# A change to a kernel

A Trainium2 kernel in Tile for eight cores. Each change is traced through the code before it is run; then its result is given, and at the end why.

## The inputs

From the reference program:

~~~python
kernel_name = 'mk_seq_preln_d1_jaxref_r8_93c2b7'
_drawn_inputs = setup_float32
def setup_float32(seed: int=0):
    np.random.seed(seed)
    _w = jnp.asarray
    def _L0_attn_setup():
        import jax, jax.numpy as jnp
        import numpy as np
        B, T, D = (2, 256, 128)
        H, DH = (16, 64)
        BASE = 10000.0
        def _rotate_half(u):
            u1, u2 = (u[..., :u.shape[-1] // 2], u[..., u.shape[-1] // 2:])
            return jnp.concatenate((-u2, u1), axis=-1)
        def _rope_cos_sin(seq_len, dim, dtype):
            inv_freq = 1.0 / BASE ** (jnp.arange(0, dim, 2, dtype=jnp.float32) / dim)
            t = jnp.arange(seq_len, dtype=jnp.float32)
            freqs = jnp.einsum('i,j->ij', t, inv_freq)
            emb = jnp.concatenate((freqs, freqs), axis=-1)
            return (emb.astype(dtype), jnp.cos(emb).astype(dtype), jnp.sin(emb).astype(dtype))
        key = jax.random.key(0)
        k1, k2, k3 = jax.random.split(key, 3)
        x = jax.random.normal(k1, (B, T, D), dtype=jnp.float32)
        qkv_w = jax.random.normal(k2, (3 * H * DH, D), dtype=jnp.float32) * np.sqrt(2.0 / (3 * H * DH))
        out_w = jax.random.normal(k3, (D, H * DH), dtype=jnp.float32) * np.sqrt(2.0 / D)
        return {'x': x, 'qkv_w': qkv_w, 'out_w': out_w}
    _L0_attn_in = _L0_attn_setup()
    def _L0_ffn_setup():
        import jax, jax.numpy as jnp
        import numpy as np
        CAPACITY_FACTOR = 1.25
        key = jax.random.key(0)
        ks = jax.random.split(key, 6)
        B, S, H, E = (4, 512, 128, 8)
        scale = 1.0 / np.sqrt(H)
        return {'tokens': jax.random.normal(ks[0], (B, S, H), dtype=jnp.float32), 'gate_w': jax.random.normal(ks[1], (E, H), dtype=jnp.float32) * scale, 'w1': jax.random.normal(ks[2], (E, H, H), dtype=jnp.float32) * scale, 'b1': jax.random.normal(ks[3], (E, H), dtype=jnp.float32) * 0.01, 'w2': jax.random.normal(ks[4], (E, H, H), dtype=jnp.float32) * scale, 'b2': jax.random.normal(ks[5], (E, H), dtype=jnp.float32) * 0.01}
    _L0_ffn_in = _L0_ffn_setup()
    _d = {'L0_attn_x': _L0_attn_in['x'], 'L0_attn_qkv_w': _L0_attn_in['qkv_w'], 'L0_attn_out_w': _L0_attn_in['out_w'], 'L0_ffn_gate_w': _L0_ffn_in['gate_w'], 'L0_ffn_w1': _L0_ffn_in['w1'], 'L0_ffn_b1': _L0_ffn_in['b1'], 'L0_ffn_w2': _L0_ffn_in['w2'], 'L0_ffn_b2': _L0_ffn_in['b2']}
    _x0 = _d['L0_attn_x']
    _d['L0_attn_x'] = jax.random.normal(jax.random.fold_in(jax.random.key(0), 1), (2, 1024, 128), dtype=_x0.dtype)
    del _x0
    return _d
def setup_float32(seed=0):
    import zlib
    import numpy as np
    out = dict(_drawn_inputs(seed))
    spreads = {}
    factors = {}
    for name, (base, spread) in spreads.items():
        noise = np.random.default_rng([zlib.crc32(name.encode()), seed]).standard_normal(out[name].shape)
        drawn = base * np.exp(spread * noise) if base else spread * noise
        out[name] = jnp.asarray(drawn.astype(out[name].dtype))
    for name, factor in factors.items():
        out[name] = (out[name] * factor).astype(out[name].dtype)
    return out
def setup_inputs():
    return {k: jnp.asarray(v).astype(jnp.bfloat16) for k, v in setup_float32(0).items()}
~~~

## The kernel

This version passes the check below. Lines that stand in the diff are not repeated here, as marked.

~~~python
import numpy as np
import ml_dtypes
import concourse.bass as bass
import concourse.tile as tile
from concourse import mybir
BF = mybir.dt.bfloat16
F32 = mybir.dt.float32
I32 = mybir.dt.int32
ALU = mybir.AluOpType
ACTF = mybir.ActivationFunctionType
AX = mybir.AxisListType
P = 128
T = 1024
CH = 512
NCH = 2
GROUPS = [list(range(8))]
LIM = 1.0e15
CAP = 320.0
CHUNKS = [(0, 512, 128), (512, 384, 96), (896, 128, 0)]
def input_shard_spec():
    return {
        "L0_attn_x": ("core_a", None, None),
        "L0_attn_out_w": (None, ("core_b", "hbm")),
    }
def _rope_tables():
    dh = 64
    inv = 1.0 / 10000.0 ** (np.arange(0, dh, 2, dtype=np.float32) / dh)
    f = np.outer(np.arange(T, dtype=np.float32), inv).astype(np.float32)
    e = np.concatenate([f, f], axis=1)
    cos, sin = np.cos(e).T, np.sin(e).T
    sin = np.concatenate([-sin[:32], sin[32:]], axis=0)
    cos = np.concatenate([cos, cos], axis=0)
    sin = np.concatenate([sin, sin], axis=0)
    out = np.zeros((NCH, P, 2, CH), np.float32)
    for c in range(NCH):
        out[c, :, 0] = cos[:, c * CH:(c + 1) * CH]
        out[c, :, 1] = sin[:, c * CH:(c + 1) * CH]
    return out.astype(ml_dtypes.bfloat16)
def kernel(tc, ins, outs):
    nc = tc.nc
    x_d = ins["L0_attn_x"]
    w_d = ins["L0_attn_qkv_w"]
    ow_d = ins["L0_attn_out_w"]
    gw_d = ins["L0_ffn_gate_w"]
    out = outs[0]
    cs_d = nc.inline_tensor(_rope_tables(), name="rope_cs")
    sel = np.zeros((8, P, 2), np.float32)
    for r in range(8):
        sel[r, :, r // 4] = 1.0
    sel_d = nc.inline_tensor(sel, name="bsel")
    with tc.sbuf_pool(name="const", bufs=1) as cp, tc.sbuf_pool(name="work", bufs=1) as wp, \
            tc.psum_pool(name="ps", bufs=1) as pp:
        def big(name, dt=F32):
            return pp.tile([P, 2, CH] if dt == F32 else [P, 2048], dt, name=name, tag="S", bufs=3)
        xr = cp.tile([P, 8, P], BF, name="xr")
        nc.sync.dma_start(out=xr[:, 0:4], in_=x_d[0, 0:512].rearrange("(t p) d -> p t d", p=P))
        hg_s = nc.scalar.snap(nc.scalar.partition_id() % 4)
        wt = cp.tile([P, 3, 256], BF, name="wt")
        nc.scalar.dma_start(out=wt[:], in_=w_d.rearrange("(s g p h) d -> g p s (h d)", s=3, g=4, p=P, h=2)[bass.ds(hg_s, 1)].rearrange("g p s e -> p (g s) e"))
        cs = cp.tile([P, NCH, 2, CH], BF, name="cs")
        nc.sync.dma_start(out=cs[:, 0], in_=cs_d[0])
        nc.sync.dma_start(out=xr[:, 4:8], in_=x_d[0, 512:1024].rearrange("(t p) d -> p t d", p=P))
        pid_y = nc.sync.partition_id()
        hg_y = nc.sync.snap(pid_y % 4)
        pid_y = nc.sync.snap(pid_y)
        ow = cp.tile([P, 256], BF, name="ow")
        nc.sync.dma_start(out=ow[:], in_=ow_d[:, :])
        nc.sync.dma_start(out=cs[:, 1], in_=cs_d[1])
        gw = cp.tile([8, P], BF, name="gw")
        nc.sync.dma_start(out=gw[:], in_=gw_d[:, :])
        bs = cp.tile([P, 2], F32, name="bs")
        nc.sync.dma_start(out=bs[:], in_=sel_d[bass.ds(pid_y, 1)].rearrange("o p t -> p (o t)"))
        xo = []
        for k, (q0, n, m) in enumerate(CHUNKS[:2]):
# ... lines 75 to 122 stand in the diff
            for i in range(4):
# ... lines 124 to 158 stand in the diff
            o, i = va[c][:, :, :, 0:64], ps[:].rearrange("p i (h d) -> p i h d", h=4)
            if c == 0:
# ... lines 161 to 233 stand in the diff
        xg = []
        def outproj(k):
            q0, n, m = CHUNKS[k]
            m_ = m or P
            ps = [pp.tile([P, 2, 136], F32, name=f"op{k}{b}", tag="S", bufs=3) for b in range(2 if m else 1)]
            for i in range(4 if m else 1):
                o = ps[i // 2][0:m_, i % 2]
                for p in range(2):
                    lt = OT[p][k][:, i * m_:(i + 1) * m_]
                    nc.tensor.matmul(o[:, :], lt, oT[:, p, 0:136], start=(p == 0), stop=False, skip_group_check=True)
                    nc.tensor.matmul(o[:, 128:136], lt, oT[:, p, 136:144], start=False, stop=(p == 1), skip_group_check=True)
            if m:
                for b, e in enumerate((nc.scalar.copy, nc.vector.tensor_copy)):
                    e(snd[k][:, 2 * b:2 * b + 2, 0:64].bitcast(BF), ps[b][0:m_, :, 0:128])
                    e(snd[k][:, 2 * b:2 * b + 2, 64:72], ps[b][0:m_, :, 128:136])
                nc.gpsimd.tensor_copy(snd[k][:, 4:8], snd[k][:, 0:4])
                pat = dict(rearrange="R P S F -> S P R F")
                src = snd[k][:]
# ... lines 252 to 259 stand in the diff
                inc = cc.remote_dma_broadcast_einops(rx[k][:], src, remote_sem=cc.sems[0], **pat)
                cc.wait_inc(cc.sems[0], inc, acquire=[rx[k][:]])
        x1 = [cp.tile([m, P], BF, name=f"x1{k}") for k, (q0, n, m) in enumerate(CHUNKS[:2])]
        allx = [cp.tile([m, 8, P], BF, name=f"allx{k}") for k, (q0, n, m) in enumerate(CHUNKS[:2])]
        oh = [cp.tile([m, 8], BF, name=f"oh{k}") for k, (q0, n, m) in enumerate(CHUNKS[:2])]
        hv = nc.vector.snap((nc.vector.partition_id() // 4) * 4)
        def top2(dst, lg, tg, m):
            m8 = wp.tile([m, 8], F32, name=f"m8{tg}")
            nc.vector.max(m8[:], lg)
            nc.vector.tensor_scalar(dst, lg, m8[:, 1:2], None, ALU.is_ge)
        def finish(k):
            q0, n, m = CHUNKS[k]
            xp = big(f"xp{k}")
            nc.tensor.matmul(xp[0:m, 0, 0:P], idb[0:m, 0:m], xo[k][:], start=True, stop=False)
            for r in range(8):
                nc.tensor.matmul(xp[0:m, 0, 0:P], idm[0:m, r // 4, 0:m], rx[k][:, r, 0:64].bitcast(BF), start=False, stop=(r == 7))
            nc.vector.tensor_copy(x1[k][:], xp[0:m, 0, 0:P])
            with tc.collective(replica_groups=GROUPS, shared_outs=[allx[k][:]], sems=1) as cc:
                inc = cc.remote_dma_broadcast_einops(allx[k][:], x1[k][:], remote_sem=cc.sems[0], repeat="R P F -> S P R F")
                cc.wait_inc(cc.sems[0], inc, acquire=[allx[k][:]])
            for b in range(2):
                nc.sync.dma_start(out=out[b, q0:q0 + n].rearrange("(g p) d -> p g d", p=m), in_=allx[k][:, 4 * b:4 * b + 4])
            lg = wp.tile([m, 8], F32, name=f"lg{k}")
# ... lines 283 to 328 stand in the diff
            xoT = wp.tile([P, P], BF, name=f"xoT{tg}")
            nc.vector.tensor_copy(xoT[:, 0:m], tp[:, 0:m])
            ps = big(f"xgp{tg}")
            for i in range(2):
                nc.tensor.matmul(ps[0:m, 0, 0:8], xoT[:, 0:m], gT[:, i], start=(i == 0), stop=(i == 1))
# ... lines 334 to 348 stand in the diff
            m = CHUNKS[k][2]
            nc.tensor.matmul(cps[0:1, 0, 0:8], ones[0:m, 0:1], oh[k][:], start=(k == 0), stop=(k == 1))
        cnt = cp.tile([1, 8], F32, name="cnt")
        nc.vector.tensor_copy(cnt[:], cps[0:1, 0, 0:8])
        cnta = cp.tile([1, 8, 8], F32, name="cnta")
# ... lines 354 to 361 stand in the diff
        xp = big("xpl")
        for b in range(2):
            nc.tensor.matmul(xp[:, 0, b * P:(b + 1) * P], idb[:], xlast[:, 4 * b], start=True, stop=False)
            for r in range(4):
                nc.tensor.matmul(xp[:, 0, b * P:(b + 1) * P], idb[:], rx[2][:, 4 * b + r, 0:64].bitcast(BF), start=False, stop=(r == 3))
        xl1 = cp.tile([P, 2, P], BF, name="xl1")
        nc.scalar.copy(xl1[:], xp[:, 0, 0:256].rearrange("p (b d) -> p b d", b=2))
# ... lines 369 to 386 stand in the diff
        nc.vector.tensor_scalar(redo[:], tmn[:], 0.0, None, ALU.is_lt)
~~~

## The check

Each version is built for the chip and then run in the instruction-level simulator with its race detector on. The run must end, and the outputs must be finite and agree with the reference within bounds. A version can fail by a data race, a semaphore race, a deadlock, NaN or inf, wrong values, a read of memory that it has not written, or a refusal by the build. The simulator fills memory that was never written with NaN and refuses most reads of bytes that still belong to an earlier tile. Tile gives a tile its slot at its first write; tiles of one tag take their slots in the order in which the code first writes them, while other ready work may be reordered; a deadlock over slots is found when the kernel is built. The race detector takes semaphore waits and drains, with what follows from them, as order. Queue order serves between TensorE's matmuls and transposes, except in the row-tile case below; on another engine it does not order a compute instruction's write after an earlier compute instruction's read, whatever the distance. It also counts as data races, when nothing orders them, two engines on one PSUM bank and 32-partition quadrant, reads included; two matmuls from different row tiles of one tiling mode into one bank and quadrant; and two Pool instructions in which different Q7 cores both read or both write the same 16 partitions, the cores being counted from each operand's start partition. A wait on an engine's compute instruction covers its earlier compute instructions. Most reads of SBUF or PSUM bytes last written under another tensor's name are refused, padding included.

## Change 1, to the kernel above

~~~diff
--- before.py
+++ after.py
@@ -75,48 +75,47 @@
             t = cp.tile([m, P], BF, name=f"xo{k}")
             nc.sync.dma_start(out=t[:], in_=x_d[0, q0:q0 + n].rearrange("(g p) d -> g p d", p=m)[bass.ds(hg_y, 1)].rearrange("g p d -> p (g d)"))
             xo.append(t)
+        nc.scalar.preload_act_table_set("natural_log_exp_and_others")
+        idb = cp.tile([P, P], BF, name="idb")
+        nc.gpsimd.memset(idb[:], 1.0)
+        nc.gpsimd.affine_select(out=idb[:], in_=idb[:], pattern=[[1, P]], compare_op=ALU.is_equal, fill=0.0, base=0, channel_multiplier=-1)
         wz = cp.tile([P, CH], BF, name="wz")
         nc.vector.memset(wz[:].bitcast(F32), 0.0)
         epst = cp.tile([P, 1], F32, name="epst")
         nc.vector.memset(epst[:], 1e-5)
-        lnd = cp.tile([P, 1], F32, name="lnd")
-        nc.scalar.activation(lnd[:], epst[:], ACTF.Ln)
-        idb = cp.tile([P, P], BF, name="idb")
-        nc.gpsimd.memset(idb[:], 1.0)
-        nc.gpsimd.affine_select(out=idb[:], in_=idb[:], pattern=[[1, P]], compare_op=ALU.is_equal, fill=0.0, base=0, channel_multiplier=-1)
+        idr = cp.tile([P, P], BF, name="idr")
+        iv, rv_ = idb[:].rearrange("p (g u c) -> p g u c", u=2, c=16), idr[:].rearrange("p (g u c) -> p g u c", u=2, c=16)
+        nc.vector.tensor_copy(rv_[:, :, 0], iv[:, :, 1])
+        nc.vector.tensor_copy(rv_[:, :, 1], iv[:, :, 0])
         wrm = big("wrm")
         for i in range(6):
             nc.tensor.matmul(wrm[:, 0], wz[:, 0:P], wz[:], start=True, stop=True)
-        qz = [[cp.tile([P, 2, CH], BF, name=f"qz{p}{c}") for c in range(NCH)] for p in range(2)]
+        qm = [[cp.tile([P, 2, CH], BF, name=f"qm{p}{c}") for c in range(NCH)] for p in range(2)]
         kt = [[cp.tile([P, CH], BF, name=f"kt{p}{c}") for c in range(NCH)] for p in range(2)]
         va = [cp.tile([P, 4, 4, 65], BF, name=f"va{c}") for c in range(NCH)]
-        for c in range(NCH):
-            for p in range(2):
-                e = nc.vector if c == 0 else nc.gpsimd
-                e.memset(qz[p][c][64:128, 0, :].bitcast(F32), 0.0)
-                e.memset(qz[p][c][0:64, 1, :].bitcast(F32), 0.0)
-        for c in range(NCH):
-            nc.gpsimd.memset(va[c][:, :, :, 64:65], 1.0)
         ones = cp.tile([P, 2], BF, name="ones")
-        nc.gpsimd.memset(ones[:, 0:1], 1.0)
-        nc.gpsimd.memset(ones[:, 1:2], -1.0)
         idm = cp.tile([P, 2, P], BF, name="idm")
-        wps = big("wps", BF)
-        for i in range(6):
-            nc.tensor.transpose(wps[:, i * P:(i + 1) * P], wt[:, i // 2, (i % 2) * P:(i % 2 + 1) * P], idb[:])
+        rcs = cp.tile([P, 3, 16], F32, name="rcs")
         wT = cp.tile([P, 3, 256], BF, name="wT")
-        nc.scalar.copy(wT[:, 0:2].rearrange("d s (p h) -> d s h p", h=2), wps[:, 0:512].rearrange("d (s h p) -> d s h p", s=2, h=2))
-        nc.scalar.copy(wT[:, 2:3].rearrange("d s (p h) -> d s h p", h=2), wps[:, 512:768].rearrange("d (s h p) -> d s h p", s=1, h=2))
         wR = cp.tile([P, 2, 256], BF, name="wR")
-        src = wT[:, 0:2, :].rearrange("d s (h u c) -> d (s h) u c", u=2, c=32)
-        dst = wR[:].rearrange("d s (h u c) -> d (s h) u c", u=2, c=32)
-        nc.gpsimd.tensor_copy(dst[:, :, 0, :], src[:, :, 1, :])
-        nc.gpsimd.tensor_copy(dst[:, :, 1, :], src[:, :, 0, :])
+        def weights():
+            wps = big("wps", BF)
+            wrp = big("wrp")
+            for i in range(4):
+                nc.tensor.transpose(wps[:, i * P:(i + 1) * P], wt[:, i // 2, (i % 2) * P:(i % 2 + 1) * P], idb[:])
+            for i in range(4):
+                nc.tensor.matmul(wrp[:, 0, i * P:(i + 1) * P], wt[:, i // 2, (i % 2) * P:(i % 2 + 1) * P], idr[:], start=True, stop=True)
+            for i in range(4, 6):
+                nc.tensor.transpose(wps[:, 1024 + (i - 4) * P:1024 + (i - 3) * P], wt[:, i // 2, (i % 2) * P:(i % 2 + 1) * P], idb[:])
+            nc.scalar.copy(wT[:, 0:2].rearrange("d s (p h) -> d s h p", h=2), wps[:, 0:512].rearrange("d (s h p) -> d s h p", s=2, h=2))
+            nc.vector.tensor_copy(wR[:].rearrange("d s (p h) -> d s h p", h=2), wrp[:, 0].rearrange("d (s h p) -> d s h p", s=2, h=2))
+            nc.scalar.copy(wT[:, 2:3].rearrange("d s (p h) -> d s h p", h=2), wps[:, 1024:1280].rearrange("d (s h p) -> d s h p", s=1, h=2))
         xT = [cp.tile([P, CH], BF, name=f"xT{c}") for c in range(NCH)]
         def norm(c):
             st = wp.tile([P, 4, 6], F32, name=f"st{c}")
             mv = wp.tile([P, 4, 2], F32, name=f"mv{c}")
             rs = wp.tile([P, 4], F32, name=f"rs{c}")
+            nm = wp.tile([P, 4], F32, name=f"nm{c}")
             xl = wp.tile([P, 4, P], BF, name=f"xl{c}")
             for i in range(4):
                 nc.vector.bn_stats(st[:, i], xr[:, 4 * c + i])
@@ -124,35 +123,31 @@
                 nc.vector.bn_aggr(mv[:, i], st[:, i])
             nc.scalar.activation(rs[:], mv[:, :, 1], ACTF.Ln, bias=epst[:])
             nc.scalar.activation(rs[:], rs[:], ACTF.Exp, scale=-0.5)
+            if c == 0:
+                nc.vector.scalar_tensor_tensor(nm[:], mv[:, :, 0], -1.0, rs[:], ALU.mult, ALU.mult)
             tp = big(f"tp{c}", BF)
-            for i in range(4):
-                e = nc.vector if (i % 2 == 0 and c == 0) else nc.gpsimd
-                e.tensor_scalar(xl[:, i], xr[:, 4 * c + i], mv[:, i, 0:1], rs[:, i:i + 1], ALU.subtract, ALU.mult)
+            for i in (0, 2, 1, 3):
+                if c == 0 and i >= 2:
+                    nc.scalar.activation(xl[:, i], xr[:, 4 * c + i], ACTF.Identity, bias=nm[:, i:i + 1], scale=rs[:, i:i + 1])
+                else:
+                    e = nc.vector if c == 0 else nc.gpsimd
+                    e.tensor_scalar(xl[:, i], xr[:, 4 * c + i], mv[:, i, 0:1], rs[:, i:i + 1], ALU.subtract, ALU.mult)
                 nc.tensor.transpose(tp[:, i * P:(i + 1) * P], xl[:, i], idb[:])
-            if c == 0:
-                nc.scalar.copy(xT[c][:], tp[:, 0:CH])
-            else:
-                nc.vector.tensor_copy(xT[c][:], tp[:, 0:CH])
-        def qk(c, p):
-            for s in (1, 0):
-                ps = big(f"pj{c}{p}{s}")
-                nc.tensor.matmul(ps[:, 0], wT[:, s, p * P:(p + 1) * P], xT[c][:], start=True, stop=True)
-                nc.tensor.matmul(ps[:, 1], wR[:, s, p * P:(p + 1) * P], xT[c][:], start=True, stop=True)
-                m = wp.tile([P, 2, CH], BF, name=f"m{c}{p}{s}", tag="m", bufs=4)
-                if c == 0 and p == 0 and s == 1:
-                    r = wp.tile([P, 2, CH], BF, name="rawk")
-                    nc.scalar.copy(r[:], ps[:])
-                    nc.gpsimd.tensor_tensor(m[:, 0], r[:, 0], cs[:, c, 0], ALU.mult)
-                    nc.vector.tensor_tensor(m[:, 1], r[:, 1], cs[:, c, 1], ALU.mult)
-                else:
-                    nc.vector.tensor_tensor(m[:], ps[:], cs[:, c], ALU.mult)
-                e = nc.vector if c == 0 and p == 0 else nc.gpsimd
-                if s == 0:
-                    e.tensor_tensor(qz[p][c][0:64, 0], m[0:64, 0], m[0:64, 1], ALU.add)
-                    e.tensor_tensor(qz[p][c][64:128, 1], m[64:128, 0], m[64:128, 1], ALU.add)
-                else:
-                    e.tensor_tensor(kt[p][c][:], m[:, 0], m[:, 1], ALU.add)
+            nc.vector.tensor_copy(xT[c][:], tp[:, 0:CH])
+        def proj(c, p, s):
+            ps = big(f"pj{c}{p}{s}")
+            nc.tensor.matmul(ps[:, 0], wT[:, s, p * P:(p + 1) * P], xT[c][:], start=True, stop=True)
+            nc.tensor.matmul(ps[:, 1], wR[:, s, p * P:(p + 1) * P], xT[c][:], start=True, stop=True)
+            m = qm[p][c] if s == 0 else wp.tile([P, 2, CH], BF, name=f"m{c}{p}", tag="m", bufs=2)
+            src = ps
+            if c == 0 and s == 0:
+                src = wp.tile([P, 2, CH], BF, name=f"raw{c}{p}", tag="raw", bufs=2)
+                nc.scalar.copy(src[:], ps[:])
+            nc.vector.tensor_tensor(m[:], src[:], cs[:, c], ALU.mult)
+            if s == 1:
+                nc.vector.tensor_tensor(kt[p][c][:], m[:, 0], m[:, 1], ALU.add)
         def vproj(c):
+            nc.gpsimd.memset(va[c][:, :, :, 64:65], 1.0)
             ps = pp.tile([P, 4, 256], F32, name=f"pv{c}", tag="S", bufs=3)
             for i in range(4):
                 nc.tensor.matmul(ps[:, i], xT[c][:, i * P:(i + 1) * P], wT[:, 2], start=True, stop=True)
@@ -161,73 +156,82 @@
                 nc.scalar.copy(o, i)
             else:
                 nc.vector.tensor_copy(o, i)
-        dmx = cp.tile([P, 3, 2, 16], F32, name="dmx")
-        nc.gpsimd.memset(dmx[:], 1.0)
         OT = [[cp.tile([P, n], BF, name=f"OT{p}{k}") for k, (q0, n, m) in enumerate(CHUNKS)] for p in range(2)]
-        def attend(k, heads):
-            q0, n, _ = CHUNKS[k]
-            nt = n // P
-            t0 = q0 // P
-            c, off = q0 // CH, q0 % CH
-            nh = len(heads)
-            tg = f"{k}{heads[0]}"
-            per = 1 if nh * nt * 65 <= 512 else nh
-            accs = [pp.tile([P, nh // per, nt, 65], F32, name=f"acc{tg}{b}", tag="acc", bufs=2) for b in range(per)]
-            hb = nh // per
-            nk = t0 + nt
-            jj = 2 if nh * n * 2 <= 1024 else 1
-            for j0 in range(0, nk, jj):
-                i0 = max(0, j0 - t0) if jj == 1 else 0
+        class Attend:
+            def __init__(self, k, heads):
+                self.k, self.heads = k, heads
+                q0, n, _ = CHUNKS[k]
+                self.n, self.nt, self.t0 = n, n // P, q0 // P
+                self.c, self.off = q0 // CH, q0 % CH
+                nh = self.nh = len(heads)
+                self.tg = f"{k}{heads[0]}"
+                self.per = 1 if nh * self.nt * 65 <= 512 else nh
+                self.hb = nh // self.per
+                self.accs = None
+                self.nk = self.t0 + self.nt
+                self.jj = 2 if k == 2 else 1
+            def step(self, j0):
+                n, nt, t0, c, off, nh, heads, hb, tg = self.n, self.nt, self.t0, self.c, self.off, self.nh, self.heads, self.hb, self.tg
+                if self.accs is None:
+                    self.accs = [pp.tile([P, hb, nt, 65], F32, name=f"acc{tg}{b}", tag="acc", bufs=2) for b in range(self.per)]
                 ps = big(f"s{tg}{j0}")
-                pt = wp.tile([P, 2, CH], BF, name=f"p{tg}{j0}", tag="pt", bufs=4)
-                if jj == 1:
-                    psv, ptv = ps[:].unsqueeze(1), pt[:].unsqueeze(1)
-                    psv = [ps[:, h, 0:n] for h in range(nh)]
-                    ptv = [pt[:, h, 0:n] for h in range(nh)]
-                    for a, h in enumerate(heads):
-                        nc.tensor.matmul(ps[:, a, i0 * P:n], kt[h // 2][j0 // 4][:, (j0 % 4) * P:(j0 % 4 + 1) * P],
-                                         qz[h // 2][c][:, h % 2, off + i0 * P:off + n], start=True, stop=True)
-                    nc.scalar.activation(pt[:, 0:nh, i0 * P:n], ps[:, 0:nh, i0 * P:n], ACTF.Exp, scale=0.125)
+                pt = wp.tile([P, 2, CH], BF, name=f"p{tg}{j0}", tag="pt", bufs=6)
+                i0 = max(0, j0 - t0) if self.jj == 1 else 0
+                blk = {}
+                for jx in range(self.jj):
+                    j = j0 + jx
+                    for pr in range(nh // 2):
+                        w0 = (jx * 2 + pr) * P if self.jj == 2 else i0 * P
+                        w1 = w0 + P if self.jj == 2 else n
+                        for u in range(2):
+                            for a in range(2):
+                                h = heads[2 * pr + a]
+                                r0 = 64 * a
+                                nc.tensor.matmul(ps[:, a, w0:w1], kt[h // 2][j // 4][r0:r0 + 64, (j % 4) * P:(j % 4 + 1) * P],
+                                                 qm[h // 2][c][r0:r0 + 64, u, off + i0 * P:off + n], start=(u == 0), stop=(u == 1))
+                        for a in range(2):
+                            for i in range(i0, nt):
+                                b0 = w0 + (i - i0) * P
+                                blk[jx, 2 * pr + a, i] = pt[:, a, b0:b0 + P]
+                if self.jj == 2:
+                    nc.scalar.activation(pt[:], ps[:], ACTF.Exp, scale=0.125)
                 else:
-                    assert n == P
-                    for jx in range(2):
-                        j = j0 + jx
-                        for a, h in enumerate(heads):
-                            nc.tensor.matmul(ps[:, jx, a * P:(a + 1) * P], kt[h // 2][j // 4][:, (j % 4) * P:(j % 4 + 1) * P],
-                                             qz[h // 2][c][:, h % 2, off:off + n], start=True, stop=True)
-                    nc.scalar.activation(pt[:, :, 0:nh * P], ps[:, :, 0:nh * P], ACTF.Exp, scale=0.125)
-                for jx in range(jj):
+                    nc.scalar.activation(pt[:, :, i0 * P:n], ps[:, :, i0 * P:n], ACTF.Exp, scale=0.125)
+                for jx in range(self.jj):
                     j = j0 + jx
                     if j >= t0:
-                        if jj == 1:
-                            dg = pt[:, 0:nh, i0 * P:(i0 + 1) * P]
+                        if self.jj == 1:
+                            dg, pat = pt[:, :, i0 * P:(i0 + 1) * P], [[0, 2], [1, P]]
                         else:
-                            dg = pt[:, jx, 0:nh * P].rearrange("p (h q) -> p h q", q=P)
-                        nc.gpsimd.affine_select(out=dg, in_=dg, pattern=[[0, nh], [1, P]], compare_op=ALU.is_ge,
+                            dg, pat = pt[:, :, jx * 256:jx * 256 + 256].rearrange("p a (b q) -> p a b q", q=P), [[0, 2], [0, 2], [1, P]]
+                        nc.gpsimd.affine_select(out=dg, in_=dg, pattern=pat, compare_op=ALU.is_ge,
                                                 fill=0.0, base=0, channel_multiplier=-1)
-                    for a, h in enumerate(heads):
-                        for i in range(max(0, j - t0), nt):
-                            lt = pt[:, a, i * P:(i + 1) * P] if jj == 1 else pt[:, jx, a * P:(a + 1) * P]
-                            nc.tensor.matmul(accs[a // hb][:, a % hb, i, :], lt, va[j // 4][:, j % 4, h, :],
+                    for i in range(max(0, j - t0), nt):
+                        for a, h in enumerate(heads):
+                            nc.tensor.matmul(self.accs[a // hb][:, a % hb, i, :], blk[jx, a, i], va[j // 4][:, j % 4, h, :],
                                              start=(j == 0 and i == 0 and a % hb == 0), stop=(j == t0 + i), skip_group_check=True)
-            rc = wp.tile([P, nh, nt], F32, name=f"rc{tg}")
-            o = wp.tile([P, nt, nh, 64], BF, name=f"o{tg}")
-            for b in range(per):
-                nc.vector.reciprocal(rc[:, b * hb:(b + 1) * hb].unsqueeze(3), accs[b][:, :, :, 64:65])
-                nc.vector.tensor_tensor(o[:, :, b * hb:(b + 1) * hb, :].rearrange("p i h d -> p h i d"), accs[b][:, :, :, 0:64],
-                                        rc[:, b * hb:(b + 1) * hb].unsqueeze(3).to_broadcast([P, hb, nt, 64]), ALU.mult)
-                fl = dmx[:, k, :, (heads[0] + b * hb) * nt:(heads[0] + (b + 1) * hb) * nt].rearrange("p t (h i) -> p t h i", i=nt)
-                nc.vector.tensor_copy(fl[:, 0].unsqueeze(3), accs[b][:, :, :, 64:65])
-                nc.gpsimd.tensor_copy(fl[:, 1], rc[:, b * hb:(b + 1) * hb])
-            for pr in range(nh // 2):
-                p = heads[2 * pr] // 2
-                tp = big(f"ot{tg}{pr}", BF)
-                for i in range(nt):
-                    nc.tensor.transpose(tp[:, i * P:(i + 1) * P], o[:, i, 2 * pr:2 * pr + 2].rearrange("p h d -> p (h d)"), idb[:])
-                if k == 2 and pr == 1:
-                    nc.scalar.copy(OT[p][k][:], tp[:, 0:n])
-                else:
-                    nc.vector.tensor_copy(OT[p][k][:], tp[:, 0:n])
+            def steps(self):
+                return [lambda j=j: self.step(j) for j in range(0, self.nk, self.jj)]
+            def fin(self):
+                k, n, nt, nh, heads, hb, tg = self.k, self.n, self.nt, self.nh, self.heads, self.hb, self.tg
+                o = wp.tile([P, nt, nh, 64], BF, name=f"o{tg}")
+                for b, acc in enumerate(self.accs):
+                    rc = rcs[:, k, (heads[0] + b * hb) * nt:(heads[0] + (b + 1) * hb) * nt].rearrange("p (h i) -> p h i", i=nt).unsqueeze(3)
+                    nc.vector.reciprocal(rc, acc[:, :, :, 64:65])
+                    nc.vector.tensor_tensor(o[:, :, b * hb:(b + 1) * hb, :].rearrange("p i h d -> p h i d"), acc[:, :, :, 0:64],
+                                            rc.to_broadcast([P, hb, nt, 64]), ALU.mult)
+                for pr in range(nh // 2):
+                    p = heads[2 * pr] // 2
+                    tp = big(f"ot{tg}{pr}", BF)
+                    for i in range(nt):
+                        nc.tensor.transpose(tp[:, i * P:(i + 1) * P], o[:, i, 2 * pr:2 * pr + 2].rearrange("p h d -> p (h d)"), idb[:])
+                    if k == 2 and pr == 1:
+                        nc.scalar.copy(OT[p][k][:], tp[:, 0:n])
+                    else:
+                        nc.vector.tensor_copy(OT[p][k][:], tp[:, 0:n])
+        def run(*lists):
+            for f in [f for l in lists for f in l]:
+                f()
         SW = [72, 72, 80]
         snd = [cp.tile([m or P, 8 if m else 1, w], F32, name=f"snd{k}") for k, ((q0, n, m), w) in enumerate(zip(CHUNKS, SW))]
         rx = [cp.tile([m or P, 8, w], F32, name=f"rx{k}") for k, ((q0, n, m), w) in enumerate(zip(CHUNKS, SW))]
@@ -252,8 +256,13 @@
             else:
                 nc.scalar.copy(snd[k][:, 0, 0:64].bitcast(BF), ps[0][:, 0, 0:128])
                 nc.scalar.copy(snd[k][:, 0, 64:72], ps[0][:, 0, 128:136])
-                nc.gpsimd.memset(snd[k][:, 0, 73:80], 0.0)
-                nc.vector.reduce_max(snd[k][:, 0, 72:73], dmx[:].rearrange("p a b c -> p (a b c)"), axis=AX.X)
+                nc.gpsimd.memset(snd[k][:, 0, 74:80], 0.0)
+                rf = rcs[:].rearrange("p a b -> p (a b)")[:, 0:36]
+                mm = wp.tile([P, 2], F32, name="mm")
+                nc.vector.tensor_reduce(mm[:, 0:1], rf, axis=AX.X, op=ALU.max)
+                nc.vector.tensor_reduce(mm[:, 1:2], rf, axis=AX.X, op=ALU.min)
+                nc.vector.tensor_scalar(snd[k][:, 0, 72:73], mm[:, 0:1], LIM, None, ALU.is_gt)
+                nc.vector.tensor_scalar(snd[k][:, 0, 73:74], mm[:, 1:2], 1.0 / LIM, None, ALU.is_lt)
                 pat = dict(repeat="R P F -> S P R F")
                 src = snd[k][:, 0]
             with tc.collective(replica_groups=GROUPS, shared_outs=[rx[k][:]], sems=1) as cc:
@@ -283,46 +292,38 @@
             nc.vector.tensor_reduce(lg[:], rx[k][:, bass.ds(hv, 4), 64:72].rearrange("p r e -> p e r"), axis=AX.X, op=ALU.add)
             nc.vector.tensor_tensor(lg[:], lg[:], xg[k][:], ALU.add)
             top2(oh[k][:], lg[:], k, m)
-        norm(0)
-        qk(0, 0)
-        vproj(0)
-        qk(0, 1)
-        attend(0, [0, 1])
-        norm(1)
-        gsum = wp.tile([8, 1], F32, name="gsum")
-        gwf = wp.tile([8, P], F32, name="gwf")
-        nc.gpsimd.tensor_scalar(gwf[:], gw[:], 1.0 / P, None, ALU.mult)
-        nc.vector.reduce_sum(gsum[:], gwf[:], axis=AX.X)
-        nc.gpsimd.tensor_scalar(gwf[:], gw[:], gsum[:], None, ALU.subtract)
-        g2 = wp.tile([8, 2, P], BF, name="g2")
-        nc.gpsimd.tensor_copy(g2[:, 0], gwf[:])
-        nc.gpsimd.tensor_tensor(g2[:, 1], gwf[:], g2[:, 0], ALU.subtract)
-        wps2 = big("wps2", BF)
-        for i in range(2):
-            nc.tensor.transpose(wps2[:, i * P:(i + 1) * P], ow[:, i * P:(i + 1) * P], idb[:])
-            nc.tensor.transpose(wps2[:, 256 + i * 8:264 + i * 8], g2[:, i], idb[0:8, 0:8])
+        gT = cp.tile([P, 2, 8], BF, name="gT")
         oT = cp.tile([P, 2, 144], BF, name="oT")
-        gT = cp.tile([P, 2, 8], BF, name="gT")
-        nc.vector.tensor_copy(oT[:, :, 0:128], wps2[:, 0:256].rearrange("p (a b) -> p a b", b=P))
-        nc.vector.tensor_copy(gT[:], wps2[:, 256:272].rearrange("p (a b) -> p a b", b=8))
-        gps = big("gps")
-        for p in range(2):
+        xlast = cp.tile([P, 8, P], BF, name="xlast")
+        def gate_rows():
+            gsum = wp.tile([8, 1], F32, name="gsum")
+            gwf = wp.tile([8, P], F32, name="gwf")
+            g2 = wp.tile([8, 2, P], BF, name="g2")
+            nc.vector.reduce_sum(gsum[:], gw[:], axis=AX.X)
+            nc.vector.tensor_scalar(gsum[:], gsum[:], 1.0 / P, None, ALU.mult)
+            nc.vector.tensor_scalar(gwf[:], gw[:], gsum[:], None, ALU.subtract)
+            nc.vector.tensor_copy(g2[:, 0], gwf[:])
+            nc.vector.tensor_tensor(g2[:, 1], gwf[:], g2[:, 0], ALU.subtract)
+            nc.gpsimd.memset(ones[:, 0:1], 1.0)
+            nc.gpsimd.memset(ones[:, 1:2], -1.0)
+            for b in range(2):
+                nc.gpsimd.tensor_scalar(idm[:, b], idb[:], bs[:, b:b + 1], None, ALU.mult)
+            return g2
+        def out_weights(g2):
+            wps2 = big("wps2", BF)
             for i in range(2):
-                nc.tensor.matmul(gps[:, 0, p * 8:p * 8 + 8], ow[:, p * P:(p + 1) * P], gT[:, i], start=(i == 0), stop=(i == 1))
-        gwo = wp.tile([P, 2, 8], F32, name="gwo")
-        nc.vector.tensor_copy(gwo[:], gps[:, 0, 0:16].rearrange("p (a b) -> p a b", b=8))
-        nc.gpsimd.tensor_copy(oT[:, :, 128:136], gwo[:])
-        nc.gpsimd.tensor_tensor(oT[:, :, 136:144], gwo[:], oT[:, :, 128:136], ALU.subtract)
-        for b in range(2):
-            nc.gpsimd.tensor_scalar(idm[:, b], idb[:], bs[:, b:b + 1], None, ALU.mult)
-        qk(1, 0)
-        attend(0, [2, 3])
-        vproj(1)
-        qk(1, 1)
-        xlast = cp.tile([P, 8, P], BF, name="xlast")
-        with tc.collective(replica_groups=GROUPS, shared_outs=[xlast[:]], sems=1) as cc:
-            inc = cc.remote_dma_broadcast_einops(xlast[:], xr[:, 7], remote_sem=cc.sems[0], repeat="R P F -> S P R F")
-            cc.wait_inc(cc.sems[0], inc, acquire=[xlast[:]])
+                nc.tensor.transpose(wps2[:, i * P:(i + 1) * P], ow[:, i * P:(i + 1) * P], idb[:])
+                nc.tensor.transpose(wps2[:, 256 + i * 8:264 + i * 8], g2[:, i], idb[0:8, 0:8])
+            nc.vector.tensor_copy(gT[:], wps2[:, 256:272].rearrange("p (a b) -> p a b", b=8))
+            nc.vector.tensor_copy(oT[:, :, 0:128], wps2[:, 0:256].rearrange("p (a b) -> p a b", b=P))
+            gps = big("gps")
+            for p in range(2):
+                for i in range(2):
+                    nc.tensor.matmul(gps[:, 0, p * 8:p * 8 + 8], ow[:, p * P:(p + 1) * P], gT[:, i], start=(i == 0), stop=(i == 1))
+            gwo = wp.tile([P, 2, 8], F32, name="gwo")
+            nc.vector.tensor_copy(gwo[:], gps[:, 0, 0:16].rearrange("p (a b) -> p a b", b=8))
+            nc.vector.tensor_copy(oT[:, :, 128:136], gwo[:])
+            nc.vector.tensor_tensor(oT[:, :, 136:144], gwo[:], oT[:, :, 128:136], ALU.subtract)
         def xgate(tg, rows, m):
             tp = big(f"xgt{tg}", BF)
             nc.tensor.transpose(tp[:, 0:m], rows, idb[0:m, 0:m])
@@ -334,15 +335,61 @@
             t = cp.tile([m, 8], F32, name=f"xg{tg}")
             nc.vector.tensor_copy(t[:], ps[0:m, 0, 0:8])
             return t
+        A = {(k, h): Attend(k, [h, h + 1]) for k in (0, 1) for h in (0, 2)}
+        A[2] = Attend(2, [0, 1, 2, 3])
+        weights()
+        norm(0)
+        proj(0, 0, 1)
+        proj(0, 0, 0)
+        vproj(0)
+        proj(0, 1, 0)
+        a = A[0, 0].steps()
+        run(a[0:1])
+        proj(0, 1, 1)
+        run(a[1:4])
+        norm(1)
+        A[0, 0].fin()
+        a = A[0, 2].steps()
+        run(a[0:1])
+        proj(1, 0, 0)
+        run(a[1:3])
+        proj(1, 0, 1)
+        run(a[3:4])
+        a = A[1, 0].steps()
+        run(a[0:1])
+        A[0, 2].fin()
+        run(a[1:2])
+        vproj(1)
+        g2 = gate_rows()
+        run(a[2:3])
+        out_weights(g2)
+        run(a[3:4])
         outproj(0)
-        attend(1, [0, 1])
-        for k in range(2):
-            xg.append(xgate(k, xo[k][:], CHUNKS[k][2]))
+        run(a[4:5])
+        proj(1, 1, 0)
+        run(a[5:7])
+        proj(1, 1, 1)
+        A[1, 0].fin()
+        with tc.collective(replica_groups=GROUPS, shared_outs=[xlast[:]], sems=1) as cc:
+            inc = cc.remote_dma_broadcast_einops(xlast[:], xr[:, 7], remote_sem=cc.sems[0], repeat="R P F -> S P R F")
+            cc.wait_inc(cc.sems[0], inc, acquire=[xlast[:]])
+        a = A[1, 2].steps()
+        run(a[0:1])
+        xg.append(xgate(0, xo[0][:], CHUNKS[0][2]))
+        run(a[1:2])
+        xg.append(xgate(1, xo[1][:], CHUNKS[1][2]))
+        run(a[2:4])
+        finish(0)
+        run(a[4:7])
+        A[1, 2].fin()
+        a = A[2].steps()
+        run(a[0:1])
+        outproj(1)
+        run(a[1:2])
         xgl = [xgate(f"l{b}", xlast[:, 4 * b], P) for b in range(2)]
-        finish(0)
-        attend(1, [2, 3])
-        outproj(1)
-        attend(2, [0, 1, 2, 3])
+        run(a[2:4])
+        A[2].fin()
+        outproj(2)
         finish(1)
         cps = big("cps")
         for k in range(2):
@@ -354,8 +401,7 @@
         with tc.collective(replica_groups=GROUPS, shared_outs=[cnta[:]], sems=1) as cc:
             inc = cc.remote_dma_broadcast_einops(cnta[:], cnt[:], remote_sem=cc.sems[0], repeat="R P F -> S P R F")
             cc.wait_inc(cc.sems[0], inc, acquire=[cnta[:]])
-        outproj(2)
-        prev = cp.tile([1, 16], F32, name="prev")
+        prev = cp.tile([1, 40], F32, name="prev")
         nc.vector.memset(prev[:], 0.5)
         nc.vector.tensor_reduce(prev[:, 0:8], cnta[:].rearrange("p r e -> p e r"), axis=AX.X, op=ALU.add)
         nc.vector.tensor_scalar(prev[:, 0:8], prev[:, 0:8], CAP + 0.5, None, ALU.subtract)
@@ -369,18 +415,16 @@
         nc.sync.dma_start(out=out[:, 896:1024].rearrange("b p d -> p b d"), in_=xl1[:])
         ohl = cp.tile([P, 2, 8], BF, name="ohl")
         lgl = wp.tile([P, 2, 8], F32, name="lgl")
-        flg = cp.tile([P, 8], BF, name="flg")
         for b in range(2):
             nc.vector.tensor_reduce(lgl[:, b], rx[2][:, 4 * b:4 * b + 4, 64:72].rearrange("p r e -> p e r"), axis=AX.X, op=ALU.add)
             nc.vector.tensor_tensor(lgl[:, b], lgl[:, b], xgl[b][:], ALU.add)
             top2(ohl[:, b], lgl[:, b], f"l{b}", P)
-        nc.vector.tensor_scalar(flg[:].unsqueeze(2), rx[2][:, :, 72:73], LIM, None, ALU.is_gt)
         cpl = big("cpl")
-        nc.tensor.matmul(cpl[0:1, 0, 8:16], ones[:, 1:2], flg[:], start=True, stop=True)
+        nc.tensor.matmul(cpl[0:1, 0, 8:40], ones[:, 1:2], rx[2][:, :, 72:74].bitcast(BF), start=True, stop=True)
         for b in range(2):
             nc.tensor.matmul(cpl[0:1, 0, 0:8], ones[:, 0:1], ohl[:, b], start=(b == 0), stop=(b == 1))
-        tot = wp.tile([1, 16], F32, name="tot")
-        nc.vector.tensor_tensor(tot[:], cpl[0:1, 0, 0:16], prev[:], ALU.add)
+        tot = wp.tile([1, 40], F32, name="tot")
+        nc.vector.tensor_tensor(tot[:], cpl[0:1, 0, 0:40], prev[:], ALU.add)
         tmn = wp.tile([1, 1], F32, name="tmn")
         nc.vector.tensor_reduce(tmn[:], tot[:], axis=AX.X, op=ALU.min)
         redo = cp.tile([1, 1], I32, name="redo")
~~~

### Trace

1. Hunks in order.
   - Head: `preload_act_table_set` replaces the `lnd` Ln; `idb` moves up; `idr` is new.
   - Operands: `qz` (zero-padded, memset) becomes `qm` with no memset. `rcs` [P,3,16] F32 is new. `weights()` builds `wT` from `wps` and `wR` from `wrp` (tag S).
   - `norm` adds `nm` and ACT Identity; `proj` uses tags m (2) and raw (2); the `va` ones column moves into `vproj`.
   - `Attend` replaces `attend`: 64-row score matmuls, tags acc (2), S (3), pt (6); `fin` writes `rcs`. The `dmx` memset and its copies go.
   - `outproj(2)`: `snd` columns 72 and 73 come from the max and min of `rf`.
   - `gate_rows`, `out_weights` and a new interleaving of steps; the `xlast` collective and `outproj(2)` move.
   - Tail: `prev` and `tot` grow to 40, `flg` goes, and one matmul takes the flags bitcast to BF.

2. Does `wR` still hold the rotated halves? Weight row e = 2p + h, so swapping 32-wide halves in e swaps 16-wide halves in p. `idr` column n equals `idb` column n^16, so the matmul gives out[d, n] = wt[n^16, d], and the same "(p h)" rearrange stores it. Four outputs of 128 F32 columns fill `wrp` bank 0 exactly (512). Each has `start=True` and none accumulates. The V transposes go to bf16 column 1024, byte 2048, which is bank 1. The rotation is correct.

3. Scores: q·k = Σ k·(q cos) + Σ k·(q_rot sin). `qm` holds the two products in index u, and the u loop sums them with `start=(u == 0)`. Both halves of `qm` are fully written by `tensor_tensor(m[:], ...)`, so the missing memsets are not needed. Could the two row tiles (r0 = 0 and 64) meet in one PSUM bank? The output is `ps[:, a, w0:w1]` with r0 = 64·a, and [P,2,512] F32 gives one 2 KiB bank per a. The Trainium skill's page on PSUM forbids different row tiles in one bank at once; here each bank sees one row tile. For k = 2 the groups (jx, pr) occupy columns 0, 128, 256 and 384, each finished before the next `start` in that bank clears its bits, since matmuls complete in program order. The separation by a settles it.

4. `pt` coverage. For k = 0, j0 = 3: i0 = 3, exp writes columns 384:512, and `blk` reads b0 = 384. For k = 1, j0 = 5: i0 = 1, columns 128:384, and `blk` starts at 128. For k = 2 all 512 columns of both a are written. The diagonal j = 7 is jx = 1, selecting columns 256:512, both pairs. No unwritten `pt` column is consumed.

5. acc slots. k = 0: 2·4·65 = 520 > 512, so per = 2 and one head pair takes both slots. k = 1: 390, one tile. `A[1, 0]` step 0 is issued before `A[0, 2].fin()` while both slots are held. Is that a deadlock? The slots are freed by `fin`'s `reciprocal` and `tensor_tensor` on VectorE, which depend only on `A[0, 2]`'s completed matmuls. The transposes behind them on PE are not needed for the release. So acc10 waits and then proceeds. `A[1, 2]` and `A[2]` each start after an earlier `fin`; no cycle appears. Accumulation bits: with i outer and a inner, the first matmul in each bank is j = 0, i = 0, a = 0, the one with `start`; the later columns overwrite on clear bits.

6. S slots: `wrm`, `wps`, `wrp` take three. `wrm` frees after its matmuls, and both others are evacuated inside `weights()`. `outproj(0)` takes two tiles and copies both out immediately. Readers of each S tile depend on no later S tile, so the chain drains.

7. Early uses: `gT` and `oT` are written in `out_weights` before `outproj(0)` and `xgate`; `idm` and `ones` in `gate_rows` before `finish(0)`; `xg[0]` is appended before `finish(0)`; the `xlast` collective precedes `xgate("l0")`. All are in order.

8. Who writes `rcs`? It is a new name, so every line naming it is in the diff: its tile call, the slice in `fin`, and `rf`. No memset of it exists. In `fin` the columns are (heads[0] + b·hb)·nt up to (heads[0] + (b+1)·hb)·nt in row k.
   - k = 0, nt = 4: 0:4, 4:8, 8:12, 12:16, so flat 0 to 15.
   - k = 1, nt = 3, hb = 2: 0:6 and 6:12, so flat 16 to 27.
   - k = 2, nt = 1, hb = 4: 0:4, so flat 32 to 35.

   Row 1 columns 12 to 15, flat 28 to 31, have no writer.

9. Who reads them? `rf = rcs[:].rearrange("p a b -> p (a b)")[:, 0:36]` covers flat 0 to 35, including 28 to 31. `nc.vector.tensor_reduce(mm[:, 0:1], rf, axis=AX.X, op=ALU.max)` reads all 36, and the min reduce does likewise. The old `dmx` had the same gaps but `nc.gpsimd.memset(dmx[:], 1.0)` filled them; the change removes that memset with no counterpart. The four words per partition are therefore never-written SBUF, NaN-filled, at `outproj(2)`, on every schedule and every core.

10. Remaining places. `snd[2]` columns 0:64, 64:72, 72, 73 and 74:80 are all written. The flag matmul: [P,8,2] F32 as BF is [P,8,4], 32 columns, filling 8:40; 1.0 splits into bf16 0 and 1.0, so a set flag still counts. `tot` reads 40 written columns and `prev` has 40. `nm` is written before its Identity use. `preload_act_table_set` is a call whose definition is not printed; the skill does say that identity is filler in every table set.

11. Weighing: no race, cycle or illegal operand was found ahead of `outproj(2)`. The certain fault is the reduce over `rcs` flat columns 28 to 31. It can also be seen as NaN on the way, but the act itself is a read of never-written memory. The forecast is failure by that read at the first `tensor_reduce` over `rf`.

Verdict before the run: it reads memory that it has not written, or goes out of bounds (chance of passing: 4 in 100).

### Result

The version read memory that it had not written, or went out of bounds.

~~~text
concourse.bass_interp.WorkerFailure: Worker process crashed during simulation: 2 (exit code 1), 3 (exit code 1), 4 (exit code 1), 5 (exit code 1), 7 (exit code 1), 8 (exit code 1)
Worker 2 raised RuntimeError: Attempt to read data for sbuf tensor rcs_155 (id: 30) accessed memory that's partially uninitialized
(The other workers' errors are in this exception's `raised`, and on stderr.)
~~~

## Trying a fix

Steps 8 and 9 of the trace found this. The message's `rcs_155` is the tile `rcs`, partially uninitialized at flat columns 28 to 31, which `rf` reads. The repair supplies a neutral 1.0 there; row 1, columns 12:16 is exactly that gap.

~~~diff
--- before.py
+++ after.py
@@ -97,4 +97,5 @@
         idm = cp.tile([P, 2, P], BF, name="idm")
         rcs = cp.tile([P, 3, 16], F32, name="rcs")
+        nc.gpsimd.memset(rcs[:, 1, 12:16], 1.0)
         wT = cp.tile([P, 3, 256], BF, name="wT")
         wR = cp.tile([P, 2, 256], BF, name="wR")
~~~

All 36 columns read through `rf` are now written. The value 1.0 is neither above `LIM` nor below `1.0 / LIM`, so it raises no flag. The memset adds no space and shares no byte with the reciprocals. The remaining risk is a second fault after `outproj(2)`, in `finish(1)`, the count exchange or the 40-column flag sum, which the failed run never reached; recounting those lines shows none. Chance of passing: 86 in 100.

The patched version passed the check.

The run confirms that writing the gap ends the refusal and that nothing later in the kernel fails the check; the patched version was not run on a chip. The patch cures the fault: the four columns now hold a neutral value, so neither reduce can pick up a leftover. It gives up no part of the change, only one small Pool memset more. No other place needs the same mending.

## Why change 1 failed

The deciding rule, that unwritten memory may not be read, is the checker's, stated under "The check". Before the change `nc.gpsimd.memset(dmx[:], 1.0)` protected the same gaps.

On a chip (not run) the code has leftover SBUF bytes entering a max and a min, so `tensor_scalar` against `LIM` could set a false flag, feeding `redo`.

The trace in hindsight. The forecast before the first run was right, and steps 8 and 9 decided it.

Step 5 has one inexact detail: for k = 0, where hb = 1, the first matmul into the second acc tile has a = 1, not a = 0; it also carries `start`, since `a % hb == 0`, so the conclusion stands. Step 10 leaves `preload_act_table_set` undefined, and steps 5 and 6 rest on slot reasoning. The simulation started, so the build found no slot deadlock in the failing version, and the patched version keeps those lines and passes. No second fault showed.

To carry over. When a change replaces a memset-filled statistics tile with one written only by its producers, add up the producers' column ranges for each chunk and compare them with the flattened range that a later reduce reads.
